# A change to a kernel

A Trainium2 kernel in raw Bass. Each change is traced through the code before it is run; then its result is given, and at the end why.

## The inputs

The reference program's inputs, by name, type and shape:

~~~text
x: float32 [3125, 128]
src: int32 [103125]
dst: int32 [103125]
edge_attr_64: float32 [103125, 64]
L0_gnn_W1: float32 [128, 128]
L0_gnn_b1: float32 [128]
L0_gnn_W2: float32 [128, 128]
L0_gnn_b2: float32 [128]
L1_gnn_W: float32 [128, 128]
L1_gnn_att: float32 [4, 32]
L2_gnn_gamma: float32 [128]
L2_gnn_beta: float32 [128]
L2_gnn_Wl: float32 [128, 256]
L2_gnn_bl: float32 [256]
L2_gnn_Wr: float32 [128, 256]
L2_gnn_br: float32 [256]
L2_gnn_att: float32 [2, 128]
L2_gnn_res_W: float32 [128, 128]
L2_gnn_bias: float32 [128]
L3_gnn_k2f_W: float32 [64, 128]
L3_gnn_Wi: float32 [128, 128]
L3_gnn_bi: float32 [128]
L3_gnn_Wj: float32 [128, 128]
L3_gnn_bj: float32 [128]
L3_gnn_res_int_W1: float32 [3, 128, 128]
L3_gnn_res_int_b1: float32 [3, 128]
L3_gnn_res_int_W2: float32 [3, 128, 128]
L3_gnn_res_int_b2: float32 [3, 128]
L3_gnn_dense_W: float32 [128, 128]
L3_gnn_dense_b: float32 [128]
L3_gnn_u: float32 [128]
L3_gnn_res_at_W1: float32 [2, 128, 128]
L3_gnn_res_at_b1: float32 [2, 128]
L3_gnn_res_at_W2: float32 [2, 128, 128]
L3_gnn_res_at_b2: float32 [2, 128]
~~~

## The kernel

This version passes the check below. Parts that the changes do not touch are left out, as marked.

~~~python
from contextlib import ExitStack
import numpy as np
import concourse.bass as bass
from concourse import mybir
ALU = mybir.AluOpType
ACT = mybir.ActivationFunctionType
AX = mybir.AxisListType
F32 = mybir.dt.float32
I32 = mybir.dt.int32
BF16 = mybir.dt.bfloat16
FP16 = mybir.dt.float16
P = 128
# ... lines 13 to 17 left out
SUB = 4
TILE = P * SUB
SENT = SUB - 1
RING = 4
DEEP = 6
DIGIT = 64
COUNT = 2 * SUB
ROUND = 1.5 * 2 ** 23
FAR = 2.0 ** 100
NEAR = 2.0 ** 97
CHUNK = 512
BANKS = 8
GROUP = 24
BATCH = 4
MERGED = 8
LN_EPS = 1e-5
HEADS1 = 4
HEADS2 = 2
STRIDE1 = WIN
STRIDE2 = 32
def ceil_div(a, b):
    return -(-a // b)
class Tile:
    def __init__(self, t, slot, rounds):
        self.t, self.slot, self.rounds = t, slot, rounds
        self.two = slot % 2
def over_tiles(eng, tiles, stages, head=1, ring=RING):
    full = tiles // ring
    def step(s_round, s_slot, static):
        for lag, stage in stages:
            slot = (s_slot - lag) % ring
            rounds = s_round if s_slot >= lag else s_round - 1
            t = rounds * ring + slot
            if not static or 0 <= t < tiles:
                stage(Tile(t, slot, rounds))
    for s in range(head * ring):
        step(s // ring, s % ring, True)
    with eng.Fori(head, full) as i:
        for s in range(ring):
            step(i, s, False)
    for s in range(full * ring, tiles + max(lag for lag, _ in stages)):
        step(s // ring, s % ring, True)
def wait_count(eng, sem, count):
    if not isinstance(count, int) or count > 0:
        eng.wait_ge(sem, count)
class Kernel:
    def __init__(self, nc, ctx, ins, out):
        self.nc, self.ctx, self.ins, self.out = nc, ctx, ins, out
        self.n_nodes = ins["x"].shape[1] * P
        self.blocks = ins["x"].shape[1]
        self.tiles = ins["src_flat"].shape[0]
    def sb(self, name, shape, dt=F32):
        return self.ctx.enter_context(self.nc.sbuf_tensor(name, shape, dt))
class Heads:
    def __init__(self, k, layer, heads, stride, tiles):
        self.heads, self.stride, self.cells = heads, stride, heads * stride
        self.zs = 1 if layer == 1 else heads
        self.att = [k.sb(f"att_cells{layer}_{h}", [F, self.cells]) for h in range(self.zs)]
        self.far = k.sb(f"far{layer}", [HROWS, self.cells], BF16)
        self.place = k.sb(f"place{layer}", [self.cells, WIN])
# ... lines 78 to 83 left out
    def sem(self, name):
        s = self.ctx.enter_context(self.nc.semaphore(f"{self.name}_{name}"))
        self.sems.append(s)
        return s
# ... lines 88 to 106 left out
def load_everything(k):
# ... lines 108 to 125 left out
    k.src_i = k.scores[:, 3 * nq:4 * nq].bitcast(I32)
    k.dst_i = k.cell.bitcast(I32)
# ... lines 128 to 131 left out
    k.base_i = k.sb("base_i", [P, T], I32)
# ... lines 133 to 135 left out
    k.passes_i = k.sb("passes_i", [P, 1], I32)
    k.rebuild_i = k.sb("rebuild_i", [P, 1], I32)
    k.spare = k.sb("spare", [P, 1])
    k.small = k.sb("small", [P, 16])
    k.picked = k.sb("picked", [P, 3 * SUB])
    k.node_top = k.fa[0:HEADS2, :]
    k.node_sum = k.h[:, :, :].rearrange("p b f -> p (b f)")[0:HEADS2, :]
    k.node_sums1 = [half[0:HEADS1, :] for half in (k.fb, k.fa)]
    k.rows = k.wide[:, :, :].rearrange("p a n -> p (a n)")[:, 0:T * WIN]
    k.best = k.sb("best", [1, 2 * HEADS1])
    k.running = k.sb("running", [1, HEADS1])
    k.inverse = k.sb("inverse", [P, B * HEADS1])
    k.soft1 = Heads(k, 1, HEADS1, STRIDE1, T)
    k.soft2 = Heads(k, 2, HEADS2, STRIDE2, T)
    k.neg_raw = k.sb("neg_raw", [k.soft1.cells, 2])
    k.neg_top = k.sb("neg_top", [k.soft1.cells, T])
    k.weight_sum = k.sb("weight_sum", [k.soft1.cells, T])
    k.factor = k.sb("factor", [k.soft1.cells, T])
    k.iota_i = k.wide[:, 0, 0:k.cells].bitcast(I32)
    k.iota_c = k.sb("iota_c", [P, k.cells], FP16)
    k.iota_d = k.sb("iota_d", [P, DIGIT], BF16)
    k.iota_pi = k.sb("iota_pi", [P, 1], I32)
    k.iota_p = k.sb("iota_p", [P, 1])
    k.iota_w = k.sb("iota_w", [P, 1])
    k.always = k.sb("always", [P, 1])
    k.ident = k.sb("ident", [P, P])
    k.ones = k.sb("ones", [P, P])
    k.lower = k.sb("lower", [P, P])
    k.eps = k.sb("eps", [P, 1])
# ... lines 165 to 171 stand in the diff
        for i in range(DEEP - RING)]
    k.msg = [k.sb(f"msg{i}", [P, SUB, F]) for i in range(2)]
    k.dst_pair = [k.sb(f"dst_pair{i}", [HROWS, 2 * TILE], BF16) for i in range(DEEP // 2)]
    k.dst_row = [k.dst_pair[i // 2][:, i % 2 * TILE:(i % 2 + 1) * TILE] for i in range(DEEP)]
    k.onehot_t = [k.sb(f"onehot_t{i}", [HROWS, TILE], BF16) for i in range(DEEP // 2)]
    k.window = [k.sb(f"window{i}", [WROWS, 2 * F], BF16) for i in range(DEEP)]
    k.zact = [k.sb(f"zact{i}", [P, 2, TILE]) for i in range(2)]
    k.raised = [k.msg[i][:, :, :].rearrange("p j f -> p (j f)") for i in range(2)]
    k.tile_rows = [k.sb(f"tile_rows{i}", [k.soft2.cells, F]) for i in range(2)]
    k.top_cells = [k.sb(f"top_cells{i}", [k.soft2.cells, WIN]) for i in range(2)]
    k.counts = [a[:, :, :].rearrange("p a n -> p (a n)").bitcast(FP16)[:, 0:GROUP * k.cells].rearrange(
        "p (t c) -> p t c", c=k.cells) for a in (k.wide, k.fab)]
    k.cell_hot = [k.g[i][:, :, :].rearrange("p j f -> p (j f)").bitcast(FP16)[:, 0:SUB * k.cells].rearrange(
        "p (j c) -> p j c", c=k.cells) for i in range(RING)]
    k.low_hot = [k.zact[i % 2][:, i // 2, :].bitcast(FP16)[:, 0:TILE].rearrange("p (j n) -> p j n", n=P)
                 for i in range(RING)]
    k.src_row = [k.zact[i][:, 1, :].bitcast(I32) for i in range(2)]
    k.edge_rows = [k.sb(f"edge_rows{i}", [P, TILE]) for i in range(2)]
    k.attr = [rows[0:64, :] for rows in k.edge_rows]
    k.table1 = nc.dram_tensor("table1", [N, F], F32).ap()
    k.table2 = nc.dram_tensor("table2", [N, 2 * F], F32).ap()
    k.parts1 = nc.dram_tensor("parts1", [N, PARTS, F], BF16).ap()
    k.parts2 = nc.dram_tensor("parts2", [N, PARTS, 2 * F], BF16).ap()
    k.isd = nc.dram_tensor("isd", [N], F32).ap()
    k.local_rows = nc.dram_tensor("local_rows", [T, TILE], BF16).ap()
# ... lines 197 to 200 left out
    k.sources = k.sb("sources", [P, T * SUB], I32)
    early = k.sources[:, :].bitcast(F32)
# ... lines 203 to 372 left out
def local_blocks(k):
    cols = k.tiles * SUB
    return [(b, b * P, min(P, cols - b * P)) for b in range(ceil_div(cols, P))]
# ... lines 376 to 404 left out
def choose_passes(k, n_edges):
    nc = k.nc
    passes = ceil_div(k.n_nodes, WIN)
# ... lines 408 to 491 left out
class Rows:
    def __init__(self, weight, bias, table, parts):
        self.weight, self.bias, self.table, self.parts = weight, bias, table, parts
        self.width = weight.shape[1]
def project(k, name, src, jobs, clears=(), residual=None, late=(), fetch=()):
    J, cs = len(jobs), chunks(k.n_nodes)
    width = jobs[0].width
    per = CHUNK // width
    units = [(lo, min(lo + per, k.blocks)) for lo in range(0, k.blocks, per)]
    U, S = len(units), RING
# ... lines 502 to 506 left out
    def columns(u):
        return (units[u][1] - units[u][0]) * width
    def rows(u, i):
        n = columns(u)
        kept = held[:, u * CHUNK:u * CHUNK + n] if jobs[i].table is not None else flat(u % S)[:, 0:n]
        return kept.rearrange("p (b f) -> p b f", f=width)
    def rest(u):
        return flat(u % S)[:, CHUNK:CHUNK + columns(u)].rearrange("p (b f) -> p b f", f=width)
    def piece(u):
        size = PARTS * CHUNK
        return pieces[:, (u % S) * size:(u % S) * size + PARTS * columns(u)].rearrange("p (b c f) -> p b c f",
                                                                                      c=PARTS, f=width)
    def bank(n):
        return k.bank[n % BANKS]
    with Stage(k, name) as st:
# ... lines 522 to 526 left out
        with st.block() as block:
            @block.tensor
            def _(pe):
                for u, (lo, hi) in enumerate(units):
                    for i, job in enumerate(jobs):
                        n = u * J + i
                        wait_count(pe, taken, n + 1 - BANKS)
                        for b in range(lo, hi):
                            mm = pe.matmul(bank(n)[:, (b - lo) * width:(b - lo + 1) * width],
# ... lines 536 to 543 left out
            def _(dve):
                for ap, value in clears:
                    dve.memset(ap, value).then_inc(cleared, 1)
                for u in range(U):
                    for i, job in enumerate(jobs):
                        n = u * J + i
                        dve.wait_ge(ready, n + 1)
                        if job.table is None:
                            wait_count(dve, cut1, u + 1 - S)
                        got = bank(n)[:, 0:columns(u)].rearrange("p (b f) -> p b f", f=width)
                        if job.bias is None:
                            dve.tensor_copy(rows(u, i), got).then_inc(taken, 1)
                        else:
                            dve.tensor_tensor(rows(u, i), got, job.bias.unsqueeze(1).to_broadcast(
                                [P, units[u][1] - units[u][0], width]), ALU.add).then_inc(taken, 1)
                if residual is not None:
                    dve.wait_ge(residual_ready, len(cs))
                    for i in range(S):
                        dve.wait_ge(stored[i], 16 * ceil_div(U - i, S))
# ... lines 563 to 566 left out
            def _(act):
                for n in range(U + 2):
                    if n < U:
                        act.wait_ge(taken, n * J + split + 1)
                        wait_count(act, stored[n % S], 16 * (n // S))
                        act.copy(piece(n)[:, :, 0, :], rows(n, split)).then_inc(rounded[0], 1)
# ... lines 573 to 584 left out
            def _(pool):
                for n in range(U + 1):
                    if n < U:
                        pool.wait_ge(rounded[0], n + 1)
                        wait_count(pool, rounded[2], n + 1 - S)
                        pool.tensor_tensor(rest(n), rows(n, split), piece(n)[:, :, 0, :],
# ... lines 591 to 597 left out
            def _(sp):
                def store_rows(u):
                    lo, hi = units[u]
                    for i, job in enumerate(jobs):
                        if job.table is not None:
                            sp.wait_ge(taken, u * J + i + 1)
                            sp.dma_start(job.table[lo * P:hi * P, :].rearrange("(b p) f -> p b f", p=P),
                                         rows(u, i)).then_inc(kept, 16)
# ... lines 606 to 617 left out
                wait_count(sp, kept, 16 * U * sum(job.table is not None for job in jobs))
                wait_count(sp, fetched, 16 * len(fetch))
                for i in range(S):
                    sp.wait_ge(stored[i], 16 * ceil_div(U - i, S))
def split_rows(k, name, rows, rest, parts):
    width = rows.shape[1] // k.blocks
    groups = [(b, min(b + 5, k.blocks)) for b in range(0, k.blocks, 5)]
    G = len(groups)
    def cut(a, g):
        return a[:, groups[g][0] * width:groups[g][1] * width]
    with Stage(k, name) as st:
        rounded, left = ([st.sem(f"rounded{c}") for c in range(PARTS)],
                         [st.sem(f"left{c}") for c in range(PARTS - 1)])
        with st.block() as block:
            @block.scalar
            def _(act):
                for g in range(G):
                    act.copy(cut(parts[0], g), cut(rows, g)).then_inc(rounded[0], 1)
# ... lines 636 to 640 left out
            def _(dve):
                for c in range(PARTS - 1):
                    for g in range(G):
# ... lines 644 to 646 left out
                        dve.tensor_tensor(cut(rest, g), cut(rows if c == 0 else rest, g), cut(parts[c], g),
# ... lines 648 to 724 left out
                            [P, at.stop - at.start, F]), ALU.mult).then_inc(normed, 1)
                    pool.wait_ge(normed, G)
                if total is not None:
                    pool.tensor_tensor(total[:, :, :], total[:, :, :], src[:, :, :], ALU.add).then_inc(totalled, 1)
                    pool.wait_ge(totalled, 1)
            @block.tensor
            def _(pe):
                if turned is not None:
                    for g in range(G):
                        at = span(g)
                        pe.wait_ge(normed, g + 1)
                        for b in range(at.start, at.stop):
                            mm = pe.transpose(k.bank[g][:, (b - at.start) * P:(b - at.start + 1) * P], dst[:, b, :],
                                              k.ident[:, :])
                        mm.then_inc(turned_ready, 1)
def vector_stage(k, name, *ops):
    with Stage(k, name) as st:
        step = st.sem("step")
        with st.block() as block:
            @block.vector
            def _(dve):
                for n, op in enumerate(ops):
                    wait_count(dve, step, n)
                    op(dve).then_inc(step, 1)
# ... lines 749 to 765 stand in the diff
    reset_windows(k)
    with k.nc.Fori(0, k.passes):
        if not rows:
            place_windows(k)
        one_pass()
def count_degrees(k):
    nc, cols, highs = k.nc, k.tiles * SUB, k.n_nodes // DIGIT
    steps = cols // COUNT
    high_f, work = k.wide[:, 0, 0:cols], k.wide[:, 1, 0:cols]
    high, low = k.acc[:, 0, :].bitcast(BF16)[:, 0:cols], k.acc[:, 1, :].bitcast(BF16)[:, 0:cols]
    found = k.h[0:highs, 0, 0:DIGIT]
    iota_rows = k.msg[0][:, :, :].rearrange("p j f -> p (j f)").bitcast(BF16)[:, 0:DIGIT * COUNT].rearrange(
        "p (n c) -> p n c", c=COUNT)
    def rows(t, n, offset):
        return k.g[t.slot][:, :, :].rearrange("p j f -> p (j f)").bitcast(BF16)[
            :, offset:offset + COUNT * n].rearrange("p (n c) -> p n c", c=COUNT)
    def high_rows(t):
        return rows(t, highs, 0)
    def low_rows(t):
        return rows(t, DIGIT, COUNT * highs)
    def one_hots(eng, out, digits, n, t):
        return eng.tensor_tensor(out, digits[:, bass.ds(t.t * COUNT, COUNT)].unsqueeze(1).to_broadcast([P, n, COUNT]),
                                 iota_rows[:, 0:n, :], ALU.is_equal)
    with Stage(k, "deg") as st:
# ... lines 790 to 793 left out
        with st.block() as block:
# ... lines 795 to 798 left out
            def _(dve):
# ... lines 800 to 812 left out
                def both(t):
                    wait_count(dve, counted, t.t + 1 - RING)
                    one_hots(dve, high_rows(t), high, highs, t).then_inc(high_ready, 1)
                    one_hots(dve, low_rows(t), low, DIGIT, t).then_inc(low_ready, 1)
                over_tiles(dve, steps, [(0, both)])
# ... lines 818 to 820 left out
            def _(pe):
# ... lines 822 to 829 left out
                over_tiles(pe, steps, [(0, counts)])
# ... lines 831 to 836 left out
            def _(sp):
                sp.wait_ge(cleared, 1)
                for table in k.sums:
                    sp.dma_start(table[0:k.n_nodes, :].rearrange("(b p) f -> p b f", p=P),
                                 k.fa[:, :].rearrange("p (b f) -> p b f", f=F)).then_inc(zeroed, 16)
                    sp.dma_start(table[k.n_nodes:k.n_nodes + P, :], k.fa[:, 0:F]).then_inc(zeroed, 16)
# ... lines 843 to 855 left out
def over_groups(eng, tiles, lags, body):
# ... lines 857 to 861 left out
    def moving(pair, par, lag):
        return Group(2 * pair + par - lag, pair - (lag - par + 1) // 2, (par - lag) % 2, GROUP)
    head = ceil_div(deepest + 2, 2)
    for g in range(2 * head):
        body(*[static(g - lag) for lag in lags])
    with eng.Fori(head, full // 2) as pair:
        for par in range(2):
            body(*[moving(pair, par, lag) for lag in lags])
    for g in range(full // 2 * 2, n + deepest):
        body(*[static(g - lag) for lag in lags])
# ... lines 872 to 903 left out
def cell_one_hots(k, dve, slot, t):
    for j in range(SUB):
        q = bass.ds(t * SUB + j, 1)
# ... lines 907 to 914 left out
def window_bases(k, eng, t, n):
    return k.nc.values_load_multi_w_load_instructions(
        k.base_i[0:1, bass.ds(t, n)], engines=[eng.engine], min_val=0, max_val=k.n_nodes - WIN,
# ... lines 918 to 931 left out
def add_windows(k, pool, kept, adds_begun, added, g):
    pool.wait_ge(kept, g.g + 1)
    pool.sem_inc(adds_begun, 1)
    for lo in range(0, g.size, BATCH):
        n = min(BATCH, g.size - lo)
        for i, at in enumerate(window_bases(k, pool, g.t + lo, n)):
            wait_count(pool, added, g.t + lo + i)
            a = k.acc[:, 0, bass.ds(at, WIN)]
            pool.tensor_tensor(a, a, kept_sums(k, g)[:, (lo + i) * WIN:(lo + i + 1) * WIN],
                               ALU.add).then_inc(added, 1)
def build_counts(k, parts):
    def one_pass():
        count_cells(k)
        with Stage(k, "build") as st:
# ... lines 946 to 948 left out
            with st.block() as block:
                @block.vector
                def _(dve):
                    def hots(now):
                        if now is None:
                            return
                        for i in range(now.size):
                            wait_count(dve, counted, now.t + i + 1 - RING)
                            cell_one_hots(k, dve, i % RING, now.t + i).then_inc(hot_ready, 1)
# ... lines 958 to 966 left out
                def _(pe):
                    def counts_and_sums(now, past):
                        if past is not None:
                            wait_count(pe, kept, past.g - 1)
                        for i in range(GROUP):
                            if now is not None and i < now.size:
                                pe.wait_ge(hot_ready, now.t + i + 1)
                                wait_count(pe, evicted, now.t + i + 1 - RING)
                                cell_counts(k, pe, i % RING, k.bank[i % RING]).then_inc(counted, 1)
# ... lines 976 to 984 left out
                def _(act):
                    def evict(now, past):
# ... lines 987 to 992 left out
                        for i in range(now.size):
                            act.wait_ge(counted, now.t + i + 1)
                            act.copy(k.counts[now.par][:, i, :], k.bank[i % RING][:, 0:k.cells]).then_inc(evicted, 1)
                    over_groups(act, k.tiles, (0, 2), evict)
                @block.sync
                def _(sp):
                    def store(now):
# ... lines 1000 to 1002 left out
                        sp.dma_start(k.all_counts[bass.ds(now.t, now.size), :, :].rearrange("t p c -> p t c"),
                                     k.counts[now.par][:, 0:now.size, :]).then_inc(stored[now.par], 16)
                    over_groups(sp, k.tiles, (0,), store)
                    groups = ceil_div(k.tiles, GROUP)
                    for par in range(2):
                        sp.wait_ge(stored[par], 16 * ceil_div(groups - par, 2))
    repeated(k, one_pass)
def rebuild_counts(k):
    with Stage(k, "rebuild") as st:
        hot_ready, counted, evicted, stored, free = (st.sem("hot_ready"), st.sem("counted"), st.sem("evicted"),
                                                     st.sem("stored"), st.sem("free"))
        with st.block() as block:
# ... lines 1015 to 1030 left out
            def _(sp):
                sp.sem_inc(free, 1)
                with sp.Fori(0, k.rebuild) as t:
                    sp.wait_ge(evicted, t + 1)
                    sp.dma_start(k.all_counts[bass.ds(t, 1), :, :].rearrange("t p c -> (t p) c"),
# ... lines 1036 to 1038 left out
def sum_counted(k, parts):
    def one_pass():
        count_cells(k)
        rebuild_counts(k)
        with Stage(k, "counted") as st:
            loaded = [st.sem(f"loaded{i}") for i in range(2)]
            summed, kept, adds_begun, added = st.sem("summed"), st.sem("kept"), st.sem("adds_begun"), st.sem("added")
            with st.block() as block:
                @block.sync
                def _(sp):
                    def load(now):
# ... lines 1050 to 1052 left out
                        sp.dma_start(k.counts[now.par][:, 0:now.size, :],
                                     k.all_counts[bass.ds(now.t, now.size), :, :].rearrange("t p c -> p t c")
# ... lines 1055 to 1081 left out
def half_rounds(t):
    return t.rounds * 2 + (1 if t.slot >= 2 else 0)
def load_pair(k, sp, table, ends, dst_loaded, win_loaded, pair):
    width = table.shape[2]
    sp.dma_start(k.dst_pair[pair.slot][:, :],
                 k.local_rows.rearrange("(p two) e -> p (two e)", two=2)[bass.ds(pair.t, 1), :].to_broadcast(
                     [HROWS, 2 * TILE])).then_inc(dst_loaded[pair.slot], 16)
    for i, at in enumerate(ends):
        slot = 2 * pair.slot + i
        sp.dma_start(k.window[slot][0:WROWS, 0:width],
                     table[bass.ds(at, WIN), :, :].rearrange("n c f -> (n c) f")).then_inc(win_loaded[slot], 16)
def load_window(k, sp, table, at, dst_loaded, win_loaded, t):
    width = table.shape[2]
    sp.dma_start(k.dst_row[t.slot][:, :],
                 k.local_rows[bass.ds(t.t, 1), :].to_broadcast([HROWS, TILE])).then_inc(dst_loaded[t.slot], 16)
    sp.dma_start(k.window[t.slot][0:WROWS, 0:width],
                 table[bass.ds(at, WIN), :, :].rearrange("n c f -> (n c) f")).then_inc(win_loaded[t.slot], 16)
# ... lines 1099 to 1101 left out
def scatter_filtered(k, table):
# ... lines 1103 to 1109 left out
    def one_pass():
        load_sources(k)
        with Stage(k, "filt") as st:
            loads_begun = st.sem("loads_begun")
            dst_loaded = [st.sem(f"dst_loaded{i}") for i in range(RING)]
            win_loaded = [st.sem(f"win_loaded{i}") for i in range(RING)]
# ... lines 1116 to 1134 left out
            with st.block() as block:
                @block.sync
                def _(sp):
                    def loads(t):
                        at = window_base(k, sp, t)
                        wait_count(sp, rows_ready, t.t + 1 - RING)
                        sp.sem_inc(loads_begun, 1)
                        load_window(k, sp, table, at, dst_loaded, win_loaded, t)
                        wait_count(sp, filter_ready, t.t - 1)
                        sp.dma_start(k.attr[t.two][:, :],
                                     attr[bass.ds(t.t, 1), :, :].rearrange("o c e -> (o c) e")).then_inc(
# ... lines 1146 to 1148 left out
                        sp.dma_start(k.src_row[t.two][:, 0:SENT * P],
                                     k.ins["src_flat"][bass.ds(t.t, 1), 0:SENT * P].to_broadcast(
                                         [P, SENT * P])).then_inc(src_loaded[t.two], 16)
                    over_tiles(sp, k.tiles, [(0, loads)])
                @block.tensor
                def _(pe):
                    def rows(t):
                        pe.wait_ge(onehot_t_ready, t.t + 1)
                        pe.wait_ge(win_loaded[t.slot], (t.rounds + 1) * 16)
                        wait_count(pe, msg_ready, t.t)
                        pe.sem_inc(products_begun, 1)
                        for j in range(SUB):
                            mm = pe.matmul(rows_bank[:, j * F:(j + 1) * F],
                                           k.onehot_t[t.two][0:WROWS, j * P:(j + 1) * P],
                                           k.window[t.slot][0:WROWS, 0:F], start=True, stop=True)
                        mm.then_inc(rows_ready, 1)
# ... lines 1165 to 1202 left out
                    over_tiles(pe, k.tiles, [(1, filters), (2, dense_front), (0, rows), (2, dense_back)])
                @block.scalar
                def _(act):
# ... lines 1206 to 1215 left out
                    def copy_out(t):
# ... lines 1217 to 1219 left out
                        wait_count(act, tail_added, t.t + 2 - RING)
                        act.copy(out_flat(t)[:, 0:SENT * F + tail],
                                 joint[:, 0:SENT * F + tail]).then_inc(out_ready, 1)
                    over_tiles(act, k.tiles, [(1, split), (0, copy_rows), (2, copy_out)])
                @block.vector
                def _(dve):
                    def onehots(t):
                        wait_count(dve, rows_ready, t.t - 1)
                        dve.wait_ge(dst_loaded[t.slot], (t.rounds + 1) * 16)
# ... lines 1229 to 1237 left out
                    def source_hots(t):
# ... lines 1239 to 1242 left out
                        dve.tensor_scalar(k.source_hot[t.two], k.iota_n, k.src_c[:, bass.ds(t.t * SUB + last, 1)],
# ... lines 1244 to 1248 left out
                    def places(t):
                        mine = k.src_f[:, bass.ds(t.t * SUB, SENT)]
# ... lines 1251 to 1253 left out
                        dve.tensor_tensor(same(t)[:, 0:SENT, :], row, mine.unsqueeze(2).to_broadcast([P, SENT, P]),
# ... lines 1255 to 1262 left out
                        dve.tensor_scalar(away, mine, -1.0, k.spare[:, 0:1], ALU.mult, ALU.add).then_inc(away_ready, 1)
# ... lines 1264 to 1270 left out
                        dve.tensor_tensor(k.idx[t.slot][:, 0:SENT], row_at, mine, ALU.add).then_inc(row_ready, 1)
# ... lines 1272 to 1277 left out
                    over_tiles(dve, k.tiles, [(1, messages), (0, onehots), (1, source_hots), (1, places),
# ... lines 1279 to 1287 left out
                def _(pool):
                    def scatter(t):
                        pool.wait_ge(out_ready, t.t + 1)
                        pool.wait_ge(row_ready, t.t + 1)
                        for j in range(SENT):
                            wait_count(pool, scattered[1 - t.two][j], (half_rounds(t) + t.two) * 16)
                            pool.sem_inc(begun, 1)
                            pool.indirect_dma_start(
                                out=k.sums[j], out_offset=bass.IndirectOffsetOnAxis(
                                    ap=k.idx[t.slot][:, j:j + 1], axis=0),
                                in_=out_rows(t)[:, j, :], in_offset=None,
                                compute_op=ALU.add).then_inc(scattered[t.two][j], 16)
                    over_tiles(pool, k.tiles, [(2, scatter)])
                    for two in range(2):
                        for j in range(SENT):
                            pool.wait_ge(scattered[two][j], 16 * ceil_div(k.tiles - two, 2))
    repeated(k, one_pass, rows=True)
def attend(k, name, a, table, table_dst):
    gat = a.zs > 1
    width = F * a.zs
    cells, heads, stride = a.cells, a.heads, a.stride
    def z_bank(t, h):
        return k.bank[h * 2 + t.two]
    def score_bank(t):
        return k.bank[4 if gat else 2 + t.two][0:cells, :]
    def weight_bank(t):
        return k.bank[5 if gat else 4 + t.two][:, 0:SUB * cells]
    def sum_bank(t):
        return k.bank[6][0:cells, 0:F] if gat else k.bank[6 + t.two][:, 0:cells]
    def turned_bank(t):
        return k.bank[7][:, 0:cells]
    def own_cells(h):
        return slice(h * stride, (h + 1) * stride)
    def top_bank(t):
        return k.bank[7][0:heads, 256:256 + WIN]
    def weights(t):
        return k.edge_rows[t.two][:, 0:SUB * cells].rearrange("p (j c) -> p j c", c=cells)
# ... lines 1325 to 1331 stand in the diff
        onehot_t_ready, z_ready, slope_ready, act_ready = (st.sem("onehot_t_ready"), st.sem("z_ready"),
                                                           st.sem("slope_ready"), st.sem("act_ready"))
        score_ready, top_found, top_ready = st.sem("score_ready"), st.sem("top_found"), st.sem("top_ready")
        raised_ready, turned, weight_ready = st.sem("raised_ready"), st.sem("turned"), st.sem("weight_ready")
        sums_ready, kept = st.sem("sums_ready"), st.sem("kept")
        copied, sums_turned = st.sem("copied"), st.sem("sums_turned")
        cells_ready, top_turned, top_kept, best = (st.sem("cells_ready"), st.sem("top_turned"),
                                                   st.sem("top_kept"), st.sem("best"))
        lo = Locals(st)
        with st.block() as block:
            @block.sync
            def _(sp):
                store_locals(k, sp, lo)
                sp.wait_ge(lo.limited, 1)
                def loads(pair):
                    ends = window_bases(k, sp, pair.t * 2, 2)
                    wait_count(sp, z_ready, pair.t * 2 + 2 - DEEP)
                    sp.sem_inc(loads_begun, 1)
                    load_pair(k, sp, table_dst, ends, dst_loaded, win_loaded, pair)
# ... lines 1351 to 1359 stand in the diff
                def features(t):
                    pe.wait_ge(win_loaded[t.slot], (t.rounds + 1) * 16)
                    pe.wait_ge(onehot_t_ready, t.t + 1)
                    wait_count(pe, act_ready, t.t - 1)
                    g = gathered(k, t.slot, width)
                    for j in range(SUB):
                        pe.wait_ge(rows_loaded[t.slot][j], (t.rounds + 1) * 16)
                        for h in range(a.zs):
                            pe.matmul(z_bank(t, h)[:, j * P:(j + 1) * P], g[:, j, h * F:(h + 1) * F],
                                      k.ident[:, :], is_transpose=True, start=(j == 0), stop=False,
                                      skip_group_check=True)
                    for h in range(a.zs):
                        mm = pe.matmul(z_bank(t, h)[:, :], k.window[t.slot][0:WROWS, h * F:(h + 1) * F],
                                       k.onehot_t[t.slot % 3][0:WROWS, :], start=False, stop=True,
                                       skip_group_check=True)
                    mm.then_inc(z_ready, 1)
                def scores(t):
                    wait_count(pe, raised_ready, t.t if gat else t.t - 1)
                    pe.sem_inc(scores_begun, 1)
                    pe.matmul(score_bank(t), a.far[:, :], k.onehot_t[t.slot % 3][:, :], start=True, stop=gat,
                              skip_group_check=gat)
                    pe.wait_ge(act_ready, t.t + 1)
                    if gat:
                        for h in range(heads):
                            mm = pe.matmul(score_bank(t)[own_cells(h), :], a.att[h][:, own_cells(h)],
# ... lines 1385 to 1404 left out
                def sums(t):
                    pe.wait_ge(weight_ready, t.t + 1)
                    wait_count(pe, copied if gat else kept, t.t if gat else t.t - 1)
                    g = gathered(k, t.slot, width)
# ... lines 1409 to 1417 left out
                    mm.then_inc(sums_ready, 1)
# ... lines 1419 to 1425 left out
                if gat:
                    over_tiles(pe, k.tiles, [(3, scores), (1, features), (5, turn_sums), (4, sums), (3, turn_top),
                                             (3, turn)], head=2, ring=DEEP)
                else:
                    over_tiles(pe, k.tiles, [(2, scores), (1, features), (3, turn), (4, sums)], head=2,
                               ring=DEEP)
            @block.scalar
            def _(act):
# ... lines 1434 to 1439 left out
                            act.mul(k.zact[t.two][:, h, :], z_bank(t, h)[:, :], 0.2).then_inc(slope_ready, 1)
                    else:
                        act.activation(k.zact[t.two][:, 0, :], z_bank(t, 0)[:, :], ACT.Tanh).then_inc(act_ready, 1)
                def raise_scores(t):
                    act.wait_ge(top_ready, t.t + 1)
                    wait_count(act, turned, t.t - 1)
                    act.activation(raised(t), score_bank(t), ACT.Exp, bias=k.neg_top[0:cells, bass.ds(t.t, 1)],
                                   accum_out=k.weight_sum[0:cells, bass.ds(t.t, 1)]).then_inc(raised_ready, 1)
                def copy_sums(t):
                    act.wait_ge(sums_ready, t.t + 1)
                    wait_count(act, sums_turned, t.t - 1)
                    act.copy(k.tile_rows[t.two][:, :], sum_bank(t)).then_inc(copied, 1)
                def keep_sums(t):
                    act.wait_ge(sums_ready, t.t + 1)
                    c = F // heads
                    for h in range(heads):
                        m = act.copy(a.partial[h * c:(h + 1) * c, 0, bass.ds(t.t, 1), :].rearrange(
                            "p t n -> p (t n)"),
                            sum_bank(t)[h * c:(h + 1) * c, h * stride:h * stride + WIN])
                    m.then_inc(kept, 1)
                if gat:
                    over_tiles(act, k.tiles, [(3, raise_scores), (1, activate), (4, copy_sums)], head=2, ring=DEEP)
                else:
                    over_tiles(act, k.tiles, [(1, activate), (2, raise_scores), (4, keep_sums)], head=2, ring=DEEP)
            @block.vector
# ... lines 1465 to 1470 stand in the diff
                    make_onehot_t(k, dve, t, t.slot % 3).then_inc(onehot_t_ready, 1)
                def leaky(t):
                    for h in range(a.zs):
                        dve.wait_ge(slope_ready, t.t * a.zs + h + 1)
                        za = k.zact[t.two][:, h, :]
                        m = dve.tensor_tensor(za, za, z_bank(t, h)[:, :], ALU.max)
                    m.then_inc(act_ready, 1)
                def tops(t):
                    dve.wait_ge(score_ready, t.t + 1)
                    raw = k.neg_raw[0:cells, t.two:t.two + 1]
                    dve.tensor_reduce(raw, score_bank(t), AX.X, ALU.max, negate=True).then_inc(top_found, 1)
                    dve.wait_ge(top_found, t.t + 1)
                    dve.tensor_scalar(k.neg_top[0:cells, bass.ds(t.t, 1)], raw, NEAR, None,
                                      ALU.min).then_inc(top_ready, 1)
                    if gat:
                        wait_count(dve, top_turned, t.t - 1)
                        dve.wait_ge(top_ready, t.t + 1)
                        dve.tensor_scalar(k.top_cells[t.two][:, :], a.place[:, :],
                                          k.neg_top[0:cells, bass.ds(t.t, 1)], -1.0, ALU.mult,
                                          ALU.mult).then_inc(cells_ready, 1)
                def edge_weights(t):
                    dve.wait_ge(turned, t.t + 1)
                    wait_count(dve, sums_ready, t.t - 1)
                    dve.tensor_copy(k.edge_rows[t.two][:, 0:SUB * cells], weight_bank(t)).then_inc(weight_ready, 1)
                def best_of_nodes(t):
                    at = window_base(k, dve, t)
                    dve.wait_ge(top_turned, t.t + 1)
                    wait_count(dve, sums_turned, t.t - 1)
                    dve.tensor_copy(k.rows[0:heads, bass.ds(t.t * WIN, WIN)], top_bank(t)).then_inc(top_kept, 1)
                    wait_count(dve, best, t.t)
                    m = k.node_top[:, bass.ds(at, WIN)]
                    dve.tensor_tensor(m, m, top_bank(t), ALU.max).then_inc(best, 1)
                def keep_sums(t):
                    dve.wait_ge(sums_turned, t.t + 1)
                    dve.tensor_copy(a.partial[:, :, bass.ds(t.t, 1), :].rearrange("p z t n -> p z (t n)"),
# ... lines 1506 to 1515 stand in the diff
                             columns[0:a.cells, bass.ds(g.t, n)].unsqueeze(2).to_broadcast([a.cells, n, WIN]),
                             a.place[:, :].unsqueeze(1).to_broadcast([a.cells, n, WIN]), ALU.mult)
def tiles_of(flat, g):
    return flat[:, bass.ds(g.t * WIN, g.size * WIN)]
def merge_additive(k):
    a, heads, cells = k.soft1, HEADS1, k.soft1.cells
    flat = k.partial[:, 0:k.tiles * WIN]
    with Stage(k, "addm") as st:
        step, turned, spread, raised = st.sem("step"), st.sem("turned"), st.sem("spread"), st.sem("raised")
        factors_ready, sums_ready, rows_ready = st.sem("factors_ready"), st.sem("sums_ready"), st.sem("rows_ready")
        spread_ready, scaled, rows_kept = st.sem("spread_ready"), st.sem("scaled"), st.sem("rows_kept")
        adds_begun = st.sem("adds_begun")
        added, rows_added, rescaled = st.sem("added"), st.sem("rows_added"), st.sem("rescaled")
        new, change = k.best[0:1, 0:heads], k.best[0:1, heads:2 * heads]
        def factors(g):
            return k.raised[g.par]
        def row_sums(g):
            return k.zact[g.par][:, 0, :]
        def kept_rows(g):
            return k.zact[g.par][0:heads, 1, :]
        with st.block() as block:
            @block.vector
            def _(dve):
                dve.tensor_reduce(k.small[0:cells, 0:1], k.neg_top[0:cells, :], AX.X, ALU.min).then_inc(step, 1)
                dve.wait_ge(turned, 1)
# ... lines 1541 to 1566 left out
                def spread_and_add(now, past):
                    if now is not None:
                        wait_count(dve, spread_ready, now.g - 1)
                        scale_columns(k, dve, a, factors(now), k.factor, now).then_inc(factors_ready, 1)
                        scale_columns(k, dve, a, row_sums(now), k.weight_sum, now).then_inc(sums_ready, 1)
                    if past is not None:
# ... lines 1573 to 1577 left out
                        for lo in range(0, past.size, MERGED):
                            n = min(MERGED, past.size - lo)
                            for i, at in enumerate(window_bases(k, dve, past.t + lo, n)):
                                wait_count(dve, added, past.t + lo + i - 1)
                                w = k.acc[:, (lo + i) % 2, bass.ds(at, WIN)]
                                dve.tensor_tensor(w, w, flat[:, bass.ds((past.t + lo + i) * WIN, WIN)],
# ... lines 1584 to 1586 left out
            def _(pe):
# ... lines 1588 to 1592 left out
                def spreads(now):
# ... lines 1594 to 1597 left out
                    pe.wait_ge(sums_ready, now.g + 1)
# ... lines 1599 to 1622 left out
            def _(pool):
                pool.wait_ge(rescaled, 1)
                def rows(now):
                    if now is None:
                        return
                    pool.wait_ge(rows_kept, now.g + 1)
                    for lo in range(0, now.size, MERGED):
                        n = min(MERGED, now.size - lo)
                        for i, at in enumerate(window_bases(k, pool, now.t + lo, n)):
                            wait_count(pool, rows_added, now.t + lo + i - 1)
                            z = k.node_sums1[(lo + i) % 2][:, bass.ds(at, WIN)]
                            pool.tensor_tensor(z, z, kept_rows(now)[:, (lo + i) * WIN:(lo + i + 1) * WIN],
                                               ALU.add).then_inc(rows_added, 1)
                over_groups(pool, k.tiles, (0,), rows)
                pool.wait_ge(rows_added, k.tiles)
def merge_gat(k):
    a, heads, cells = k.soft2, HEADS2, k.soft2.cells
    flat = k.rows[0:heads, :]
    half = GROUP // 2
    with Stage(k, "gatm") as st:
        lowered, raised, sums_ready = [st.sem(f"lowered{i}") for i in range(2)], st.sem("raised"), st.sem("sums_ready")
# ... lines 1644 to 1649 left out
        def lower(eng, g, i, at):
            m = flat[:, bass.ds((g.t + i) * WIN, WIN)]
            return eng.tensor_tensor(m, m, k.node_top[:, bass.ds(at, WIN)], ALU.subtract)
        def own_tiles(g, lo, hi):
            return (0, 0) if g is None else (min(lo, g.size), min(hi, g.size))
        def lower_and_add(eng, now, past, first, last, lowered, add):
# ... lines 1656 to 1658 left out
            for b in range(0, GROUP // MERGED):
# ... lines 1660 to 1662 left out
                tops = window_bases(k, eng, now.t + lowers.start, len(lowers)) if lowers else []
                for i in range(MERGED):
                    if i < len(adds):
                        add(adds[i], ends[i])
                    if i % 2 == 0 and i // 2 < len(lowers):
                        m = lower(eng, now, lowers[i // 2], tops[i // 2])
# ... lines 1669 to 1672 left out
        with st.block() as block:
            @block.vector
            def _(dve):
                def spread_and_add(now, past):
                    if past is not None:
# ... lines 1678 to 1682 left out
                        for h in range(heads):
                            p = a.partial[:, h, bass.ds(past.t, past.size), :].rearrange("p t n -> p (t n)")
                            m = dve.tensor_tensor(p, p, k.bank[h * 2 + past.par][:, 0:n], ALU.mult)
                        m.then_inc(scaled, 1)
                    if now is not None:
                        wait_count(dve, spread_ready, now.g - 1)
                        scale_columns(k, dve, a, row_sums(now), k.weight_sum, now).then_inc(sums_ready, 1)
# ... lines 1690 to 1692 left out
                    def add(i, at):
                        wait_count(dve, added, past.t + i)
                        w = k.acc[:, :, bass.ds(at, WIN)]
                        dve.tensor_tensor(w, w, a.partial[:, :, bass.ds(past.t + i, 1), :].rearrange(
# ... lines 1697 to 1710 left out
            def _(pe):
                def spreads(now):
# ... lines 1713 to 1716 left out
                    pe.wait_ge(sums_ready, now.g + 1)
# ... lines 1718 to 1725 left out
            def _(pool):
                def rows(now, past):
                    if past is not None:
                        pool.wait_ge(rows_ready, past.g + 1)
                    def add(i, at):
                        wait_count(pool, rows_added, past.t + i)
                        z = k.node_sum[:, bass.ds(at, WIN)]
                        pool.tensor_tensor(z, z, kept_rows(past)[:, i * WIN:(i + 1) * WIN],
                                           ALU.add).then_inc(rows_added, 1)
                    lower_and_add(pool, now, past, half, GROUP, lowered[1], add)
                over_groups(pool, k.tiles, (0, 2), rows)
# ... lines 1737 to 1828 left out
def gcn_layer(k):
# ... lines 1830 to 1843 left out
    rows = k.wide[:, 0, :].rearrange("p (b f) -> p b f", f=F)
    turn_to_nodes(k, "turn1", k.acc[:, 0, :], rows)
# ... lines 1846 to 1890 left out
def additive_layer(k):
    normalise(k, "n1", k.x, k.h, turned=k.fa, func=ACT.Relu)
    project(k, "proj", k.fa, [Rows(k.w["L1_gnn_W"][:, :], None, k.table1, k.parts1)],
            clears=[(k.acc[:, :, :], 0.0), (k.node_sums1[0], 0.0), (k.running[:, :], NEAR)],
            late=[(k.node_sums1[1], 0.0)], fetch=[(k.sources[:, :], k.ins["src_edges"])])
# ... lines 1896 to 1898 left out
    repeated(k, one_pass, rows=True)
    divide_additive(k)
def gat_layer(k):
# ... lines 1902 to 1913 left out
    repeated(k, one_pass, rows=True)
# ... lines 1915 to 1963 left out
def ssp_chain(k, name, layers, fold, rest):
    cs = chunks(k.n_nodes)
    C, lag = len(cs), 3
    steps = [(n, layers[n // C], cs[n % C][0], cs[n % C][1]) for n in range(len(layers) * C)]
    with Stage(k, name) as st:
        folded, rest_ready, raised, logged = st.sem("folded"), st.sem("rest_ready"), st.sem("raised"), st.sem("logged")
        ready, taken, scaled = st.sem("ready"), st.sem("taken"), st.sem("scaled")
        with st.block() as block:
# ... lines 1972 to 1990 left out
            def _(dve):
                def begin(n, layer, lo, hi):
                    wait_count(dve, taken, n + 1 - C)
                    wait_count(dve, ready, n + 1 - C)
                    dve.tensor_scalar(fold[:, lo:hi].bitcast(I32), layer.src[:, lo:hi].bitcast(I32), 0x7FFFFFFF, None, ALU.bitwise_and).then_inc(folded, 1)
# ... lines 1996 to 2007 left out
                for n in range(len(steps) + lag):
                    if n < len(steps):
                        begin(*steps[n])
                    if n >= lag:
                        end(*steps[n - lag])
def load_sources(k):
# ... lines 2014 to 2025 left out
    with Stage(k, "srcs") as st:
        places = Locals(st)
        with st.block() as block:
# ... lines 2029 to 2035 left out
            def _(dve):
# ... lines 2037 to 2041 left out
                dve.tensor_copy(k.src_f, k.sources[:, :])
                dve.tensor_scalar(k.src_c, k.sources[:, :], float(-(N // 2)), None, ALU.add)
# ... lines 2044 to 2046 left out
def collect_sums(k):
    tables = k.sums
    total = k.h
    with Stage(k, "coll") as st:
# ... lines 2051 to 2053 left out
        with st.block() as block:
            @block.sync
            def _(sp):
                for n, table in enumerate(tables):
                    wait_count(sp, added, n - 2)
                    sp.dma_start(bufs[n % 3].rearrange("p (b f) -> p b f", f=F),
                                 table[0:k.n_nodes, :].rearrange("(b p) f -> p b f", p=P)).then_inc(loaded[n % 3], 16)
# ... lines 2061 to 2122 left out
def kernel(**inputs):
# ... lines 2124 to 2131 left out
    blocks, tiles = ceil_div(n, P), ceil_div(n_edges, 2 * TILE) * 2
# ... lines 2133 to 2153 left out
~~~

## The check

Each version is built for the chip and then run in the instruction-level simulator with its race detector on. The run must end, and the outputs must be finite and agree with the reference within bounds. A version can fail by a data race, a semaphore race, a deadlock, NaN or inf, wrong values, a read of memory that it has not written, or a refusal by the build. The simulator fills memory that was never written with NaN and refuses most reads of bytes that still belong to an earlier tile.

## Change 1, to the kernel above

~~~diff
--- before.py
+++ after.py
@@ -165,7 +165,7 @@
     k.half = k.sb("half", [P, 1])
     k.head_row = k.sb("head_row", [HEADS2, HEADS2 * P])
     k.head_mask = k.sb("head_mask", [F, HEADS1])
-    k.idx = [k.sb(f"idx{i}", [P, SUB], I32) for i in range(RING)]
+    k.idx = [k.sb(f"idx{i}", [P, SUB], I32) for i in range(DEEP)]
     spare = k.wide[:, :, :].rearrange("p a n -> p (a n)")[:, 2 * N - (DEEP - RING) * SUB * 2 * F:]
     k.g = [k.sb(f"gathered{i}", [P, SUB, 2 * F])[:, :, :] for i in range(RING)] + [
         spare[:, i * SUB * 2 * F:(i + 1) * SUB * 2 * F].rearrange("p (j f) -> p j f", f=2 * F)
@@ -749,17 +749,17 @@
 def gathered(k, slot, width):
     return k.g[slot][:, :, :].rearrange("p j f -> p (j f)")[:, 0:SUB * width].rearrange(
         "p (j f) -> p j f", f=width)
-def gather(k, pool, table, width, gathers_begun, rows_loaded, t):
+def gather(k, pool, table, width, idx_ready, gathers_begun, rows_loaded, t):
+    pool.wait_ge(idx_ready, t.t + 1)
     pool.sem_inc(gathers_begun, 1)
     g = gathered(k, t.slot, width)
     for j in range(SUB):
-        mine = k.sources[:, t.t * SUB + j:t.t * SUB + j + 1]
         pool.indirect_dma_start(out=g[:, j, :], out_offset=None, in_=table,
-                                in_offset=bass.IndirectOffsetOnAxis(ap=mine, axis=0)
+                                in_offset=bass.IndirectOffsetOnAxis(ap=k.idx[t.slot][:, j:j + 1], axis=0)
                                 ).then_inc(rows_loaded[t.slot][j], 16)
 def gather_sems(st, ring=RING):
     rows_loaded = [[st.pool_dma_sem(f"rows_loaded{i}_{j}") for j in range(SUB)] for i in range(ring)]
-    return st.sem("gathers_begun"), rows_loaded
+    return st.sem("idx_ready"), st.sem("gathers_begun"), rows_loaded
 def window_base(k, eng, t):
     return eng.value_load(k.base_i[0:1, bass.ds(t.t, 1)], min_val=0, max_val=k.n_nodes - WIN)
 def repeated(k, one_pass, rows=False):
@@ -1325,7 +1325,7 @@
     def raised(t):
         return k.raised[t.two][0:cells, :]
     with Stage(k, name) as st:
-        gathers_begun, rows_loaded = gather_sems(st, DEEP)
+        idx_ready, gathers_begun, rows_loaded = gather_sems(st, DEEP)
         loads_begun, scores_begun, turns_begun = st.sem("loads_begun"), st.sem("scores_begun"), st.sem("turns_begun")
         dst_loaded = [st.sem(f"dst_loaded{i}") for i in range(DEEP // 2)]
         win_loaded = [st.sem(f"win_loaded{i}") for i in range(DEEP)]
@@ -1351,9 +1351,9 @@
                 over_tiles(sp, k.tiles // 2, [(0, loads)], head=2, ring=DEEP // 2)
             @block.gpsimd
             def _(pool):
-                for n in range(k.tiles):
-                    wait_count(pool, sums_ready, n + 1 - DEEP)
-                    gather(k, pool, table, width, gathers_begun, rows_loaded, Tile(n, n % DEEP, n // DEEP))
+                def rows(t):
+                    gather(k, pool, table, width, idx_ready, gathers_begun, rows_loaded, t)
+                over_tiles(pool, k.tiles, [(0, rows)], head=2, ring=DEEP)
             @block.tensor
             def _(pe):
                 turn_locals(k, pe, lo)
@@ -1465,6 +1465,10 @@
             def _(dve):
                 place(k, dve, lo)
                 dve.wait_ge(lo.limited, 1)
+                def indices(t):
+                    wait_count(dve, sums_ready, t.t + 1 - DEEP)
+                    dve.tensor_copy(k.idx[t.slot][:, :],
+                                    k.sources[:, bass.ds(t.t * SUB, SUB)]).then_inc(idx_ready, 1)
                 def onehots(t):
                     wait_count(dve, score_ready, t.t + 1 - DEEP // 2)
                     dve.wait_ge(dst_loaded[t.slot // 2], (t.rounds + 1) * 16)
@@ -1506,10 +1510,12 @@
                                     turned_bank(t).rearrange(
                                         "p (z c) -> p z c", z=heads)[:, :, 0:WIN]).then_inc(kept, 1)
                 if gat:
-                    over_tiles(dve, k.tiles, [(3, tops), (0, onehots), (5, keep_sums), (1, leaky),
-                                              (3, best_of_nodes), (3, edge_weights)], head=2, ring=DEEP)
+                    over_tiles(dve, k.tiles, [(5, tops), (2, onehots), (7, keep_sums), (3, leaky),
+                                              (5, best_of_nodes), (5, edge_weights), (0, indices)],
+                               head=2, ring=DEEP)
                 else:
-                    over_tiles(dve, k.tiles, [(0, onehots), (2, tops), (3, edge_weights)], head=2, ring=DEEP)
+                    over_tiles(dve, k.tiles, [(2, onehots), (4, tops), (5, edge_weights), (0, indices)], head=2,
+                               ring=DEEP)
 def scale_columns(k, dve, a, out, columns, g):
     n = g.size
     return dve.tensor_tensor(out[0:a.cells, 0:n * WIN].rearrange("p (t n) -> p t n", n=WIN),
~~~

### Trace

**Step 1. Hunks in order.**
- `k.idx` grows from RING (4) to DEEP (6) buffers of [P, SUB] I32, 16 bytes per partition each.
- `gather` takes `idx_ready`, waits for `t.t + 1`, and reads offsets from `k.idx[t.slot][:, j:j + 1]` instead of `k.sources`. `gather_sems` returns one more semaphore.
- `attend` unpacks three values.
- The pool loop, formerly static over tiles with its own `sums_ready` wait, becomes `over_tiles(pool, ..., [(0, rows)], head=2, ring=DEEP)`.
- DVE gains `indices(t)`: wait on `sums_ready`, copy `k.sources` columns into `k.idx[t.slot]`, increment `idx_ready`.
- DVE lags rise by 2: gat becomes 5, 2, 7, 3, 5, 5 with `indices` at 0; the additive layer becomes 2, 4, 5 with `indices` at 0.

**Step 2. Operands and space.** The new buffers add 32 bytes per partition before any allocation padding, which is small, and the total cannot be formed from the printed lines. `dve.tensor_copy(k.idx[t.slot][:, :], k.sources[:, bass.ds(t.t * SUB, SUB)])` is [128, 4] I32 to [128, 4] I32, both in SBUF. VectorE is exact for integers below 2^24, per the Trainium skill's VectorE page, and the source numbers are node rows, far below that if the table fits on the chip. The offset operand stays a [P, 1] I32 column. The lines that fill `k.sources` are partly left out, but the buffer was already read as gather offsets here.

**Step 3. Is an idx slot overwritten while a gather still reads it?** `indices(6)` writes slot 0, last read by gather(0). It waits for `sums_ready >= 6 + 1 - 6 = 1`. `sums(0)` follows `features(0)` on the PE, and `features` waits on `rows_loaded[t.slot][j]` for every j at `(t.rounds + 1) * 16`. The full 16 means that the DMA has landed, so the offsets have been consumed. The same chain frees `k.g[0]` for gather(6), because gather(6) waits for `idx_ready >= 7`, which only `indices(6)` supplies. The removed pool wait is therefore covered through DVE.

**Step 4. Additive layer: can `indices`, last in its DVE step, wait on something still ahead of DVE?** Take DVE step s = 10: onehots(8), tops(6), edge_weights(5), indices(10), which needs `sums_ready >= 5`, so sums(4). PE runs sums(4) at its step 8, after scores(6), features(7) and turn(5).
- features(7) needs onehots(7), made in DVE step 9, and gather(7), released by indices(7) in DVE step 7.
- turn(5) needs raise_scores(5), hence tops(5), DVE step 9.
- sums(4) needs edge_weights(4), DVE step 9.
All lie behind DVE. Nothing in the printed lines holds this layer up.

**Step 5. Does `over_tiles` still compute t correctly for these lags?** Its lines are `slot = (s_slot - lag) % ring` and `rounds = s_round if s_slot >= lag else s_round - 1`. Only one round is ever borrowed, so this represents a lag of at most `ring`. For the additive layer the largest lag is 5 with ring 6: at s_slot 0, slot = 1 and rounds = s_round - 1, t = 6r - 5, correct. For gat, lag 5 gives the same. The remaining case is `(7, keep_sums)`, with ring 6.
- s_slot = 0: slot = -7 % 6 = 5, rounds = r - 1, t = 6(r - 1) + 5 = 6r - 1. The intended tile is 6r - 7.
- s_slot = 1: slot 0, rounds r - 1, t = 6r - 6, which is the intended value.
- s_slot = 5: slot 4, rounds r - 1, t = 6r - 2, the intended value.
So one trip in each round of six names a tile six too high.

**Step 6. First trips of the gat DVE list.** The head runs statically for s in 0..11.
- s = 0: r = 0, t = -1, skipped by `0 <= t < tiles`.
- s = 1 to 5: t = -6 to -2, skipped.
- s = 6: r = 1, slot 5, rounds 0, t = 5. The intended tile was -1, to be skipped; the guard lets 5 through whenever `tiles >= 6`.
The kernel's tile count comes from the edge count in an otherwise omitted part; GROUP = 24, the pair of Fori loops and head = 2 with ring 6 all point to many more than 6 tiles.

**Step 7. What does keep_sums(5) wait for at DVE step 6?** Its line is `dve.wait_ge(sums_turned, t.t + 1)`, that is `sums_turned >= 6`. DVE order in step 6 is tops(1), onehots(4), keep_sums(5), leaky(3), best_of_nodes(1), edge_weights(1), indices(6). The value 6 requires turn_sums(5), PE step 10. Before it the PE must pass features(5) at its step 6, which has `pe.wait_ge(onehot_t_ready, t.t + 1)` = 6. Onehots issued by DVE so far are tiles 0 to 4, so `onehot_t_ready` stops at 5. onehots(5) sits in DVE step 7, behind the blocked wait.
An earlier stop exists as well: sums(1) at PE step 5 needs edge_weights(1), which follows keep_sums in this same DVE step 6. Only edge_weights(0) has been issued, so `sums_ready` cannot exceed 1 and `sums_turned` cannot exceed 1.
DVE waits on the PE, and the PE waits on DVE. No timing lets the value reach 6, since both queues issue in program order.

**Step 8. Would another source of `sums_turned` break the cycle?** The increment is in the left-out `turn_sums` lines. DVE waits on it in `keep_sums` and `best_of_nodes`, and the PE list schedules `turn_sums` at lag 5, once per tile. One increment per tile matches `act`'s `wait_count(act, sums_turned, t.t - 1)`. The cycle stands.

**Step 9. Other gat lists.** PE lags are at most 5, scalar at most 4, pool 0 and sync 0, so they all compute t correctly. Apart from the borrowed round, the uniform shift by 2 keeps DVE's old relative order; indices(s) needs sums(s - 6), whose edge_weights(s - 6) was in step s - 1, so `indices` itself would not stall.

**Step 10. Weighing.** The idx reuse is ordered and the additive layer is expected to run through. The gat layer then blocks at DVE step 6, in the static head, on every schedule. Wrong tile numbers would also misplace partial sums, but the block comes before any result. A possible unseen caller of `gather_sems` is not counted. The forecast is a hang in the gat attend stage, from lag 7 exceeding ring 6.

Verdict before the run: it deadlocks (chance of passing: 3 in 100).

### Result

The version deadlocked.

~~~text
DeadlockException: Deadlock detected!
simulate(): machine quiescent with 8 timeline(s) still parked — deadlock:
  Core 0: DVE waits for PE, PE waits for DVE.
  The program has branches, so an instruction said to be still to come may never run.
  Core 0: DVE is stuck at I-19100 (TensorCopy, kernel.py:1509): gat_sums_turned (Sem253) is 0 and must be >= 6. PE I-17704 (Matmult, kernel.py:1424) would add 1, but comes 1 instruction after I-17703, where PE is stuck; 21 more instructions would add to it.
  Core 0: PE is stuck at I-17703 (EventSemaphore, just before kernel.py:1424): gat_best (Sem249) is 1 and must be >= 2. DVE I-19082 (TensorTensor, kernel.py:1506) adds 1 on each pass of its loop, and DVE is stuck in that loop at I-19100; 21 more instructions would add to it.
  Core 0: PL is stuck at I-17317 (EventSemaphore, just before kernel.py:757): gat_idx_ready (Sem202) is 6 and must be >= 7. DVE I-19039 (TensorCopy, kernel.py:1470) adds 1 on each pass of its loop, and DVE is stuck in that loop at I-19100; 21 more instructions would add to it.
  Core 0: SP is stuck at I-17079 (EventSemaphore, just before kernel.py:1086): gat_z_ready (Sem107) is 5 and must be >= 6. PE I-17586 (Matmult, kernel.py:1372) adds 1 on each pass of its loop, and PE is stuck in that loop at I-17703; 21 more instructions would add to it.
  ... the rest is left out
~~~

## Trying a fix

Step 5 found this fault. `over_tiles` borrows one round, so `(7, keep_sums)` names tile 5 in DVE step 6; hence `gat_sums_turned` is 0 and must be >= 6. The message's cycle closes with PE before line 1424, where `gat_best` is 1 and must be >= 2.

~~~diff
--- before.py
+++ after.py
@@ -47,5 +47,6 @@
         for lag, stage in stages:
             slot = (s_slot - lag) % ring
-            rounds = s_round if s_slot >= lag else s_round - 1
+            back = ceil_div(lag - s_slot, ring)
+            rounds = s_round - back if back else s_round
             t = rounds * ring + slot
             if not static or 0 <= t < tiles:
~~~

At slot 0, lag 7 with ring 6 now borrows two rounds, giving 6r - 7, so keep_sums(0) first runs in DVE step 7. Lags up to the ring keep their old values. With head=2 the moving round never falls below 0. The shift leaves DVE's relative order intact, and indices(s) needs only sums(s - 6). Risks are the extra expression `i - 2` in DVE's loop and a race in gat that the deadlock hid; both look small. Chance of passing: 88 in 100.

The patched version passed the check.

The pass confirms that the corrected round lets the gat layer finish; it shows no race behind the deadlock. The patch cures the index fault, adds no wait, and keeps the lags, the idx copies and the Pool loop. It gives up nothing of the change. `over_tiles` still assumes that the largest lag does not exceed `head * ring`; 7 against 12 holds here. The patched version was not run on a chip.

## Why change 1 failed

One borrowed round is right only while the lag does not exceed the ring, by the arithmetic of `over_tiles`. Before the change the largest lag was 5 with a ring of 6.

A chip would hang too (not run): VectorE's queue is strict FIFO and TensorE keeps its matmuls in program order, and the Trainium skill's page on debugging hangs names unsatisfiable waits as a cause.

The trace in hindsight. Steps 5 to 7 decided it and hold. The message settles where PE stops: at the wait for `gat_best` >= 2, before the first `sums_turned` increment, with `gat_z_ready` at 5, so `features(4)` is done and `features(5)` is not. That lies ahead of the `sums(1)` stop that step 7 named; the bound "cannot exceed 1" holds, the value being 0. Step 8 rested on the left-out `turn_sums` lines; the message confirms that a matmul there adds 1. The misplaced partial sums of step 10 would come from the same index, which the patched version corrects.

To carry over. When a change raises a stage's lag in a software-pipelined loop helper, compare the largest lag with the ring and compute the tile number at slot 0. A helper that borrows one round is wrong once the lag exceeds the ring.
